# A change to a kernel

A Trainium2 kernel in Tile for eight cores. Each change is traced through the code before it is run; then its result is given, and at the end why.

## The reference

~~~python
import numpy as np
import jax
import jax.numpy as jnp
def _softmax(x, axis=-1):
    return jax.nn.softmax(x, axis=axis)
def _gelu(x):
    return jax.nn.gelu(x, approximate=True)
def _silu(x):
    return jax.nn.silu(x)
def _sigmoid(x):
    return jax.nn.sigmoid(x)
def _layernorm(x, axis=-1, eps=1e-05):
    m = jnp.mean(x, axis=axis, keepdims=True)
    v = jnp.var(x, axis=axis, keepdims=True)
    return (x - m) / jnp.sqrt(v + eps)
def _scatter_add(tgt, idx, src, axis=0):
    return tgt.at[idx].add(src)
def _segment_sum(src, seg, n):
    return jax.ops.segment_sum(src, seg, n)
kernel_name = 'mk_adj_resnorm_d2_adj_r2_957858'
def setup_float32(seed: int=0):
    np.random.seed(seed)
    _w = jnp.asarray
    def _rec_inputs():
        import jax
        import jax.numpy as jnp
        _gk = jax.random.key(0)
        x = -0.000125 + 0.9999 * jax.random.normal(jax.random.fold_in(_gk, 1), (16, 512, 512), jnp.float32)
        _a = jax.random.bernoulli(jax.random.fold_in(_gk, 2), 0.00390625, (16, 512, 512))
        _a = jnp.logical_or(_a, jnp.swapaxes(_a, -1, -2))
        _a = jnp.logical_or(_a, jnp.eye(512, dtype=bool))
        _af = _a.astype(jnp.float32)
        _af = _af * jax.random.uniform(jax.random.fold_in(_gk, 3), (16, 512, 512), jnp.float32, 0.05, 0.999994)
        adj = _af
        return (x, adj)
    x, adj = _rec_inputs()
    def _L0_gnn_setup():
        import jax, jax.numpy as jnp
        import numpy as np
        B, N, H, E = (64, 256, 512, 4)
        BN_EPS = 1e-05
        key = jax.random.key(0)
        ks = jax.random.split(key, 6)
        x = jax.random.normal(ks[0], (B, N, H), dtype=jnp.float32)
        adj = jax.random.uniform(ks[1], (B, N, N), dtype=jnp.float32)
        stdv = 1.0 / np.sqrt(H)
        expert_w = jax.random.uniform(ks[2], (E, H, H), minval=-stdv, maxval=stdv, dtype=jnp.float32)
        r_std = 1.0 / np.sqrt(H)
        router_w = jax.random.uniform(ks[3], (H, E), minval=-r_std, maxval=r_std, dtype=jnp.float32)
        router_b = jax.random.uniform(ks[4], (E,), minval=-r_std, maxval=r_std, dtype=jnp.float32)
        bn_gamma = jnp.ones((E, H), dtype=jnp.float32)
        bn_beta = jnp.zeros((E, H), dtype=jnp.float32)
        return {'x': x, 'adj': adj, 'router_w': router_w, 'router_b': router_b, 'expert_w': expert_w, 'bn_gamma': bn_gamma, 'bn_beta': bn_beta}
    _L0_gnn_all = _L0_gnn_setup()
    _L0_gnn_in = {k: v for k, v in _L0_gnn_all.items() if k in ('router_w', 'router_b', 'expert_w', 'bn_gamma', 'bn_beta')}
    del _L0_gnn_all
    def _L1_gnn_setup():
        import jax, jax.numpy as jnp
        import numpy as np
        NUM_HEADS = 16
        key = jax.random.key(0)
        ks = jax.random.split(key, 7)
        B, N, D = (16, 256, 512)
        return {'x': jax.random.normal(ks[0], (B, N, D), dtype=jnp.float32), 'spatial_encoding': jax.random.normal(ks[1], (B, N, N), dtype=jnp.float32), 'edge_encoding': jax.random.normal(ks[2], (B, N, N), dtype=jnp.float32), 'Wq': jax.random.normal(ks[3], (D, D), dtype=jnp.float32) * D ** (-0.5), 'Wk': jax.random.normal(ks[4], (D, D), dtype=jnp.float32) * D ** (-0.5), 'Wv': jax.random.normal(ks[5], (D, D), dtype=jnp.float32) * D ** (-0.5), 'Wo': jax.random.normal(ks[6], (D, D), dtype=jnp.float32) * D ** (-0.5)}
    _L1_gnn_all = _L1_gnn_setup()
    _L1_gnn_in = {k: v for k, v in _L1_gnn_all.items() if k in ('Wq', 'Wk', 'Wv', 'Wo')}
    del _L1_gnn_all
    return {'x': x, 'adj': adj, 'L0_gnn_router_w': _L0_gnn_in['router_w'], 'L0_gnn_router_b': _L0_gnn_in['router_b'], 'L0_gnn_expert_w': _L0_gnn_in['expert_w'], 'L0_gnn_bn_gamma': _L0_gnn_in['bn_gamma'], 'L0_gnn_bn_beta': _L0_gnn_in['bn_beta'], 'L1_gnn_Wq': _L1_gnn_in['Wq'], 'L1_gnn_Wk': _L1_gnn_in['Wk'], 'L1_gnn_Wv': _L1_gnn_in['Wv'], 'L1_gnn_Wo': _L1_gnn_in['Wo']}
def reference_float32(x, adj, L0_gnn_router_w, L0_gnn_router_b, L0_gnn_expert_w, L0_gnn_bn_gamma, L0_gnn_bn_beta, L1_gnn_Wq, L1_gnn_Wk, L1_gnn_Wv, L1_gnn_Wo):
    import jax
    import jax.numpy as jnp
    def _L0_gnn_ref(x, adj, router_w, router_b, expert_w, bn_gamma, bn_beta):
        import jax, jax.numpy as jnp
        import numpy as np
        B, N, H, E = (64, 256, 512, 4)
        BN_EPS = 1e-05
        scores = x.mean(axis=1) @ router_w + router_b
        top1 = jnp.argmax(scores, axis=-1)
        n_exp = expert_w.shape[0]
        W = expert_w[top1]
        support = jnp.einsum('bnh,bhk->bnk', x, W)
        out = jnp.einsum('bnm,bmk->bnk', adj, support)
        s = jax.ops.segment_sum(out.sum(axis=1), top1, num_segments=n_exp)
        ss = jax.ops.segment_sum((out * out).sum(axis=1), top1, num_segments=n_exp)
        cnt = jax.ops.segment_sum(jnp.ones_like(top1, dtype=out.dtype), top1, num_segments=n_exp) * out.shape[1]
        cnt = jnp.maximum(cnt, 1.0)[:, None]
        mean = s / cnt
        var = ss / cnt - mean * mean
        m = mean[top1][:, None, :]
        inv = jax.lax.rsqrt(var[top1][:, None, :] + BN_EPS)
        y = (out - m) * inv * bn_gamma[top1][:, None, :] + bn_beta[top1][:, None, :]
        return jax.nn.relu(y)
    def _L1_gnn_ref(x, spatial_encoding, edge_encoding, Wq, Wk, Wv, Wo):
        import jax, jax.numpy as jnp
        import numpy as np
        NUM_HEADS = 16
        B, N, D = x.shape
        H = NUM_HEADS
        hd = D // H
        scale = D ** (-0.5)
        def split_heads(t):
            return t.reshape(B, N, H, hd).transpose(0, 2, 1, 3)
        q = split_heads(x @ Wq.T)
        k = split_heads(x @ Wk.T)
        v = split_heads(x @ Wv.T)
        bias = (spatial_encoding + edge_encoding)[:, None]
        a = jnp.einsum('bhnd,bhmd->bhnm', q, k) * scale + bias
        row_nonzero = jnp.any(a != 0, axis=-1, keepdims=True)
        a = jnp.where(row_nonzero, a, -jnp.inf)
        p = jax.nn.softmax(a, axis=-1)
        p = jnp.where(jnp.isnan(p), 0.0, p)
        o = jnp.einsum('bhnm,bhmd->bhnd', p, v)
        o = o.transpose(0, 2, 1, 3).reshape(B, N, D)
        return o @ Wo.T
    x = _layernorm(x + _L0_gnn_ref(x, adj, L0_gnn_router_w, L0_gnn_router_b, L0_gnn_expert_w, L0_gnn_bn_gamma, L0_gnn_bn_beta), axis=-1)
    x = _layernorm(x + _L1_gnn_ref(x, adj, adj, L1_gnn_Wq, L1_gnn_Wk, L1_gnn_Wv, L1_gnn_Wo), axis=-1)
    return x
_drawn_inputs = setup_float32
def setup_float32(seed=0):
    import zlib
    import numpy as np
    out = dict(_drawn_inputs(seed))
    spreads = {'L0_gnn_bn_gamma': (1.0, 0.2), 'L0_gnn_bn_beta': (0.0, 0.1)}
    factors = {'L1_gnn_Wq': 3.478, 'L1_gnn_Wk': 3.484}
    for name, (base, spread) in spreads.items():
        noise = np.random.default_rng([zlib.crc32(name.encode()), seed]).standard_normal(out[name].shape)
        drawn = base * np.exp(spread * noise) if base else spread * noise
        out[name] = jnp.asarray(drawn.astype(out[name].dtype))
    for name, factor in factors.items():
        out[name] = (out[name] * factor).astype(out[name].dtype)
    return out
def setup_inputs():
    return {k: jnp.asarray(v).astype(jnp.bfloat16) for k, v in setup_float32(0).items()}
def reference(**inputs):
    out = reference_float32(**{k: v.astype(jnp.float32) for k, v in inputs.items()})
    return jax.tree.map(lambda v: v.astype(jnp.bfloat16), out)
~~~

## The kernel

This version passes the check below. Parts that the changes do not touch are left out, as marked.

~~~python
import contextlib
from collections import deque
import numpy as np
import concourse.bass as bass
from concourse import mybir
from concourse.kernels.custom_comms.operand import get_peer_info
from concourse.libnrt import ArmIdentity
F32 = mybir.dt.float32
BF16 = mybir.dt.bfloat16
I32 = mybir.dt.int32
AF = mybir.ActivationFunctionType
ALU = mybir.AluOpType
AX = mybir.AxisListType
PE = mybir.EngineType.PE
POOL = mybir.EngineType.Pool
ACT = mybir.EngineType.Activation
DVE = mybir.EngineType.DVE
SP = mybir.EngineType.SP
NB = 2
N = 512
D = 512
T = 4
NE = 4
NH = 16
HD = 32
BN_EPS = 1e-5
LN_EPS = 1e-5
LMID = 10.0
LDEV = 50.0
NG = 2 * T + 2
ADJ2 = 36.0
QK = 64.0
G_QK = 24
GROUPS = [list(range(8))]
def input_shard_spec():
    return {
        "x": (("core_a", "core_b", "hbm"), None, None),
        "adj": (("core_a", "core_b", "hbm"), None, None),
    }
def kernel(tc, ins, outs):
    nc = tc.nc
    x, adj, out = ins["x"], ins["adj"], outs[0]
    pid = nc.sync.partition_id()
    ident_np = np.eye(128, dtype=np.float32)
    sel_np = np.zeros((128, 16), np.float32)
    for p in range(128):
        sel_np[p, p % 8] = 1.0
    sel_np[0:8, 8] = 1.0
    sel_np[8:16, 9] = 1.0
    sel_np[:, 10:14] = np.arange(4)[None, :]
    ident_d = nc.inline_tensor(ident_np, "ident_f32")
    sel_d = nc.inline_tensor(sel_np, "sel_f32")
    pa_of = {}
    for k in range(128):
        a = ArmIdentity(k, n=128)
        pa_of[a.logical] = a.pa
    with contextlib.ExitStack() as st:
        cp = st.enter_context(tc.sbuf_pool(name="const", bufs=1))
        wp = st.enter_context(tc.sbuf_pool(name="work", bufs=1))
        pp = st.enter_context(tc.sbuf_pool(name="probs", bufs=2))
        sp = st.enter_context(tc.sbuf_pool(name="small", bufs=2))
        ps = st.enter_context(tc.psum_pool(name="ps", bufs=5))
        po = st.enter_context(tc.psum_pool(name="po", bufs=2))
        pf = st.enter_context(tc.psum_pool(name="pf", bufs=1))
        def bank(dt=F32):
            return ps.tile([128, 512 if dt == F32 else 1024], dt, name="s", tag="s")
        def olbank(dt=F32):
            return po.tile([128, 512 if dt == F32 else 1024], dt, name="ol", tag="ol")
        def fbank():
            return pf.tile([128, 512], F32, name="f", tag="f")
        ms = contextlib.ExitStack()
        st.enter_context(ms)
        ms.enter_context(tc.manual_schedule(engines={PE, ACT, DVE, SP}))
        nc.scalar.preload_act_table_set("natural_log_exp_and_others")
        xn = [wp.tile([128, T, D], BF16, name=f"xn{b}", tag=f"A{b}") for b in range(NB)]
        an = [wp.tile([128, T, N], BF16, name=f"an{b}", tag=f"B{b}") for b in range(NB)]
        identf = cp.tile([128, 128], F32, name="identf")
        self32 = cp.tile([128, 16], F32, name="self32")
        rwb = cp.tile([128, T, NE], BF16, name="rwb")
        rbb = cp.tile([128, NE], BF16, name="rbb")
        gb = cp.tile([32, 128], BF16, name="gb")
        wraw = {}
        def load_w(w):
            wraw[w] = wp.tile([128, T, D], BF16, name=f"raw{w}", tag=f"R{w}")
            nc.sync.dma_start(out=wraw[w][:], in_=ins[f"L1_gnn_{w}"][:, :].rearrange("(t p) h -> p t h", p=128))
        nc.scalar.dma_start(out=identf[:], in_=ident_d[:, :])
        for b in range(NB):
            xv = x[b].rearrange("(t p) d -> p t d", p=128)
            av_ = adj[b].rearrange("(t p) m -> p t m", p=128)
            for dst, src in ((an[b], av_), (xn[b], xv)):
                if b == 0:
                    for i in range(2):
                        nc.sync.dma_start(out=dst[:, 2 * i : 2 * i + 2, :], in_=src[:, 2 * i : 2 * i + 2, :])
                else:
                    nc.sync.dma_start(out=dst[:], in_=src)
        for w in ("Wq", "Wk", "Wv"):
            load_w(w)
        nc.scalar.dma_start(out=rwb[:], in_=ins["L0_gnn_router_w"][:, :].rearrange("(t p) e -> p t e", p=128))
        nc.scalar.dma_start(out=rbb[:], in_=ins["L0_gnn_router_b"][:].partition_broadcast(128))
        nc.gpsimd.dma_start(out=self32[:], in_=sel_d[:, :])
        nc.gpsimd.dma_start(out=gb[0:16, :], in_=ins["L0_gnn_bn_gamma"][:, :].rearrange("e (t k) -> (e t) k", k=128))
        nc.gpsimd.dma_start(out=gb[16:32, :], in_=ins["L0_gnn_bn_beta"][:, :].rearrange("e (t k) -> (e t) k", k=128))
        warm = cp.tile([128, 512], BF16, name="warm")
        nc.vector.memset(warm[:], 0.0)
        def warm_pe(n, mk=fbank, w=None):
            w = mk() if w is None else w
            for _ in range(n):
                nc.tensor.matmul(w[:], lhsT=warm[:, 0:128], rhs=warm[:], start=True, stop=True)
        warm_pe(6)
        ones_f = cp.tile([128, 128], F32, name="ones_f")
        nc.vector.memset(ones_f[:], 1.0)
        ones32 = cp.tile([128, 32], BF16, name="ones32")
        nc.vector.memset(ones32[:], 1.0)
        head32 = cp.tile([128, 32], BF16, name="head32")
# ... lines 115 to 117 left out
        inv_d = cp.tile([128, 1], BF16, name="inv_d")
        nc.vector.memset(inv_d[:], 1.0 / D)
        eps = cp.tile([128, 1], F32, name="eps")
        nc.vector.memset(eps[:], LN_EPS)
        identb = cp.tile([128, 128], BF16, name="identb")
        nc.vector.tensor_copy(identb[:], identf[:])
        rwf = cp.tile([128, T, NE], F32, name="rwf")
        nc.vector.tensor_copy(rwf[:], rwb[:])
        def rsqrt_ln(dst, src):
            nc.scalar.activation(dst, src, AF.Ln, bias=eps[:])
        def rsqrt_exp(dst):
            nc.scalar.activation(dst, dst, AF.Exp, scale=-0.5)
        def rsqrt_eps(dst, src):
            rsqrt_ln(dst, src)
            rsqrt_exp(dst)
        xT = [wp.tile([128, T, N], BF16, name=f"xT{b}", tag=f"X{b}") for b in range(NB)]
        aT = [wp.tile([128, T, N], BF16, name=f"aT{b}", tag=f"D{b}") for b in range(NB)]
        eT = [wp.tile([128, T, N], BF16, name=f"eT{b}") for b in range(NB)]
        oT = [wp.tile([128, T, N], BF16, name=f"oT{b}", tag=f"Z{b}") for b in range(NB)]
        tT = [wp.tile([128, T, N], BF16, name=f"tT{b}", tag=f"F{b}") for b in range(NB)]
        wsel = [wp.tile([128, T, D], BF16, name=f"wsel{b}", tag=f"C{b}") for b in range(NB)]
        ST = cp.tile([128, NB, T, 2], F32, name="ST")
        xs = cp.tile([128, NB, T], F32, name="xs")
        sc = cp.tile([1, NB, NE], F32, name="sc")
        oh1 = cp.tile([1, NB, NE], F32, name="oh1")
        oh = cp.tile([128, NB, NE], F32, name="oh")
        idx = cp.tile([1, NB], I32, name="idx")
        iota = self32[:, 10:14]
        def transpose4(src, outs_, t_outer):
            order = [(t, h) for t in range(T) for h in range(T)] if t_outer else [(t, h) for h in range(T) for t in range(T)]
            for t, h in order:
                nc.tensor.transpose(
                    outs_[h][:, t * 128 : (t + 1) * 128], src[:, t, h * 128 : (h + 1) * 128], identb[:]
                )
        def x_transpose(b):
            tps = [bank(BF16), olbank(BF16), olbank(BF16), bank(BF16)]
            transpose4(xn[b], tps, False)
            for h in range(T):
                nc.scalar.activation(xT[b][:, h, :], tps[h][:, 0:512], AF.Copy, accum_out=xs[:, b, h : h + 1])
        def adj_transpose(b):
            tps = [bank(BF16), olbank(BF16), bank(BF16), olbank(BF16)]
            transpose4(an[b], tps, b == 0)
            for m in range(T):
                if m % 2 and b == 0:
                    nc.scalar.activation(aT[b][:, m, :], tps[m][:, 0:512], AF.Copy)
                else:
                    nc.vector.tensor_copy(aT[b][:, m, :], tps[m][:, 0:512])
        def route(b):
# ... lines 166 to 173 left out
            mx = sp.tile([1, 1], F32, name="mx")
            nc.vector.tensor_reduce(mx[:], sc[:, b, :], axis=AX.X, op=ALU.max)
            pen = sp.tile([1, NE], F32, name="pen")
            nc.vector.tensor_scalar(pen[:], sc[:, b, :], mx[:], 4.0, op0=ALU.is_lt, op1=ALU.mult)
            nc.vector.tensor_tensor(pen[:], pen[:], iota[0:1, :], op=ALU.add)
            mi = sp.tile([1, 1], F32, name="mi")
# ... lines 180 to 188 left out
        def agg(b, hs=range(T), extra_dve=None):
            for h in hs:
                tps = bank()
                for m in range(T):
                    nc.tensor.matmul(
                        tps[:], lhsT=xn[b][:, m, h * 128 : (h + 1) * 128], rhs=aT[b][:, m, :],
                        start=m == 0, stop=m == T - 1,
                    )
                nc.vector.tensor_copy(tT[b][:, h, :], tps[:])
                if extra_dve:
                    extra_dve(h)
        def expert(b, extra_act=None, extra_dve=None):
            for k in range(T):
                ops = bank()
                for h in range(T):
                    nc.tensor.matmul(
# ... lines 205 to 207 left out
                bs = sp.tile([128, 6], F32, name="bs")
# ... lines 209 to 215 left out
        rsw = {w: cp.tile([128, T], F32, name=f"rs{w}") for w in ("Wq", "Wk", "Wv")}
        def row_mean(w, t):
            junk = sp.tile([128, D], BF16, name="junk")
            nc.scalar.activation(junk[:], wraw[w][:, t, :], AF.Copy, scale=1.0 / D, accum_out=rsw[w][:, t : t + 1])
        def center(w, t):
            nc.vector.tensor_scalar(wraw[w][:, t, :], wraw[w][:, t, :], rsw[w][:, t : t + 1], None, op0=ALU.subtract)
        goodp = cp.tile([128, NG], F32, name="goodp")
        lacc = cp.tile([128, 256], F32, name="lacc")
        nc.gpsimd.memset(lacc[:], 0.0)
        aq = [wp.tile([128, 7, 1, N], BF16, name=f"aq{b}", tag=["G3", "G2"][b]) for b in range(NB)]
        def adj_square(b):
            for m in range(T):
                nc.gpsimd.tensor_tensor(aq[b][:, m, 0, :], aT[b][:, m, :], aT[b][:, m, :], op=ALU.mult)
        def adj_guard():
# ... lines 230 to 238 left out
            arow = cp.tile([128, 2 * T], F32, name="arow")
# ... lines 240 to 244 left out
        def exp_adj(b):
            for h in range(2):
                nc.scalar.activation(eT[b][:, 2 * h : 2 * h + 2], aT[b][:, 2 * h : 2 * h + 2], AF.Exp, scale=2.0)
        adj_transpose(0)
        adj_square(0)
# ... lines 250 to 258 left out
        for t in range(T):
            row_mean("Wq", t)
        agg(1, range(0, 2), extra_dve=lambda h: center("Wq", h))
        route(1)
        exp_adj(1)
        agg(1, range(2, 4), extra_dve=lambda h: center("Wq", h))
        for t in range(T):
            row_mean("Wk", t)
        def gsel_compute():
# ... lines 268 to 270 left out
            for b in range(NB):
                gtmp = sp.tile([128, 2, T, NE], F32, name="gtmp")
# ... lines 273 to 279 left out
        gbT = cp.tile([128, 2, NE, T], F32, name="gbT")
        gsel = cp.tile([128, 2, NB, T], F32, name="gsel")
# ... lines 282 to 286 left out
        ohs = cp.tile([16, NE], F32, name="ohs")
        nc.vector.tensor_scalar(ohs[:], oh[0:16, 0, :], self32[0:16, 8:9], None, op0=ALU.mult)
        nc.vector.scalar_tensor_tensor(ohs[:], oh[0:16, 1, :], self32[0:16, 9:10], ohs[:], op0=ALU.mult, op1=ALU.add)
        oha = cp.tile([128, NE], F32, name="oha")
        with tc.collective(replica_groups=GROUPS, shared_outs=[oha[:]], sems=1) as cc:
            (recv,) = cc.sems
            inc = cc.remote_dma_broadcast_einops(oha[:], ohs[:], remote_sem=recv, repeat="R p f -> S (R p) f")
            cc.wait_inc(recv, inc, acquire=[oha[:]])
        expert(0, extra_act=lambda k: row_mean("Wv", k), extra_dve=lambda k: center("Wk", k))
        expert(1, extra_dve=lambda k: k < 1 and center("Wv", k))
        wT = {w: wp.tile([128, T, D], BF16, name=f"wT{w}") for w in ("Wq", "Wk", "Wv", "Wo")}
        def transpose_w(w, act=(1, 3), tiles=range(T)):
            for h in tiles:
                tp = bank(BF16)
                for t in range(T):
                    nc.tensor.transpose(tp[:, t * 128 : (t + 1) * 128], wraw[w][:, t, h * 128 : (h + 1) * 128], identb[:])
                if h in act:
                    nc.scalar.activation(wT[w][:, h, :], tp[:, 0:512], AF.Copy)
                else:
                    nc.vector.tensor_copy(wT[w][:, h, :], tp[:, 0:512])
        transpose_w("Wo", act=range(T))
        sq = cp.tile([128, NB, T], F32, name="sq")
# ... lines 309 to 312 left out
        stm = cp.tile([16, 128], F32, name="stm")
        nc.vector.tensor_copy(stm[:], sps[0:16, 0:128])
        sta = cp.tile([128, 128], F32, name="sta")
# ... lines 316 to 319 left out
        match = cp.tile([128, NB], F32, name="match")
        mtmp = cp.tile([128, NB, NE], F32, name="mtmp")
# ... lines 322 to 331 left out
        cnt = cp.tile([128, NB], F32, name="cnt")
        rcnt = cp.tile([128, NB], F32, name="rcnt")
# ... lines 334 to 336 left out
        selm = cp.tile([128, NB, 8], F32, name="selm")
# ... lines 338 to 346 left out
        m2 = cp.tile([128, NB, T], F32, name="m2")
        mean = cp.tile([128, NB, T], F32, name="mean")
# ... lines 349 to 351 left out
        av = cp.tile([128, NB, T], F32, name="av")
        bv = cp.tile([128, NB, T], F32, name="bv")
        rsqrt_eps(av[:], m2[:])
        nc.vector.tensor_tensor(av[:], av[:], gsel[:, 0], op=ALU.mult)
        nc.vector.tensor_tensor(bv[:], mean[:], av[:], op=ALU.mult)
        nc.vector.tensor_tensor(bv[:], gsel[:, 1], bv[:], op=ALU.subtract)
        adj_guard()
        warm_pe(8, bank)
        full = slice(0, D)
        chunks = [
# ... lines 362 to 364 left out
        G = []
        ob = [wp.tile([128, T, D], BF16, name=f"ob{b}", tag=["RWv", "RWo"][b]) for b in range(NB)]
        oTn = [wp.tile([128, T, N], BF16, name=f"oTn{b}", tag=["RWq", "RWk"][b]) for b in range(NB)]
        zT = [wp.tile([128, T, N], BF16, name=f"zT{b}", tag=f"F{b}") for b in range(NB)]
        zs = [wp.tile([128, T, N], BF16, name=f"zs{b}", tag=f"C{b}") for b in range(NB)]
        qT = [wp.tile([128, T, N], BF16, name=f"qT{b}", tag=f"A{b}") for b in range(NB)]
        kT = [wp.tile([128, T, N], BF16, name=f"kT{b}", tag=f"B{b}") for b in range(NB)]
        V = [wp.tile([128, T, D], BF16, name=f"V{b}", tag=f"D{b}") for b in range(NB)]
        rstd = [cp.tile([128, T], F32, name=f"rstd{b}") for b in range(NB)]
        zq = {}
        ys = {}
        def y_tile(b, k):
            y = ys[b, k] = sp.tile([128, N], BF16, name="y", bufs=4)
            nc.scalar.activation(y[:], oT[b][:, k, :], AF.Relu, scale=av[:, b, k : k + 1], bias=bv[:, b, k : k + 1])
        for b in range(NB):
            zq[b] = wp.tile([128, 7, 1, N], BF16, name=f"zq{b}", tag=["G2", "G4"][b])[:, 0:T, 0]
        def y_tile2(b, k, eng):
            y = ys[b, k] = sp.tile([128, N], BF16, name="y", bufs=4)
            eng.tensor_scalar(
                y[:], oT[b][:, k, :], av[:, b, k : k + 1], bv[:, b, k : k + 1], op0=ALU.mult, op1=ALU.add
            )
            eng.tensor_scalar_max(y[:], y[:], 0.0)
        def z_tile(b, k, eng, eng2):
            eng.tensor_tensor(zT[b][:, k, :], ys.pop((b, k))[:], xT[b][:, k, :], op=ALU.add)
            if eng2 is not None:
                eng2.tensor_tensor(zq[b][:, k, :], zT[b][:, k, :], zT[b][:, k, :], op=ALU.mult)
        def stats_mm(b, f, ks=range(T), first=True, last=True):
            for k in ks:
                for t in range(T):
                    for i, src in enumerate((zT[b], zq[b])):
                        nc.tensor.matmul(
                            f[:, 2 * t + i : 2 * t + i + 1], lhsT=src[:, k, t * 128 : (t + 1) * 128],
                            rhs=inv_d[:], start=first and k == ks[0] and t == 0 and i == 0,
                            stop=last and k == ks[-1] and t == T - 1 and i == 1,
                        )
        mzs, vzs = {}, {}
        def stats_dve(b, f):
            mz = f[:, 0 : 2 * T].rearrange("p (t i) -> p t i", i=2)
            mc = mzs[b] = cp.tile([128, T], F32, name=f"mz{b}")
            nc.vector.tensor_copy(mc[:], mz[:, :, 0])
            vz = vzs[b] = cp.tile([128, T], F32, name=f"vz{b}")
            nc.vector.tensor_tensor(vz[:], mz[:, :, 0], mc[:], op=ALU.mult)
            nc.vector.tensor_tensor(vz[:], mz[:, :, 1], vz[:], op=ALU.subtract)
        rbc = [wp.tile([128, N], F32, name=f"rbc{b}")[:] for b in range(NB)]
        ksq = wp.tile([128, T, N], BF16, name="ksq", tag="F0")
        qsq = wp.tile([128, T, N], BF16, name="qsq", tag="X0")
        qk_max = cp.tile([128, 2], F32, name="qk_max")
        late_n = slice(256, N)
        def qk_square(d, w):
            src, dst, n = (qT, qsq, late_n) if w == "Wq" else (kT, ksq, slice(0, N))
            nc.gpsimd.tensor_tensor(dst[:, d, n], src[1][:, d, n], src[1][:, d, n], op=ALU.mult)
        def qk_norms(w, f):
            src, n = (qsq, late_n) if w == "Wq" else (ksq, slice(0, N))
            warm_pe(2, w=f)
            for d in range(T):
                nc.tensor.matmul(
                    f[32 * d : 32 * d + 32, n], lhsT=head32[:], rhs=src[:, d, n], start=True, stop=True
                )
        def qk_norm_max(w, f):
            n = late_n if w == "Wq" else slice(0, N)
            i = int(w == "Wq")
            nc.vector.tensor_reduce(qk_max[:, i : i + 1], f[:, n], axis=AX.X, op=ALU.max)
        def bcast_mm(b, f):
            for t in range(T):
                nc.tensor.transpose(
                    f[:, t * 128 : (t + 1) * 128], rstd[b][:, t : t + 1].to_broadcast([128, 128]), identf[:]
                )
        def bcast_post(b, f):
            nc.vector.tensor_copy(rbc[b], f[:])
        def zscale(b):
            for k in range(T):
                nc.gpsimd.tensor_tensor(zs[b][:, k, :], zT[b][:, k, :], rbc[b], op=ALU.mult)
        def qk_mm(b, d, w, f):
            for h in range(T):
                nc.tensor.matmul(
                    f[:], lhsT=wT[w][:, h, d * 128 : (d + 1) * 128], rhs=zT[b][:, h, :], start=h == 0, stop=h == T - 1
                )
        def qk_post(b, d, w, f, rb=None, n=slice(0, N)):
            dst = qT if w == "Wq" else kT
            nc.vector.tensor_tensor(dst[b][:, d, n], f[:, n], (rbc[b] if rb is None else rb)[:, n], op=ALU.mult)
        def v_mm(b, t, f):
            for h in range(T):
                nc.tensor.matmul(
                    f[:], lhsT=zT[b][:, h, t * 128 : (t + 1) * 128], rhs=wT["Wv"][:, h, :], start=h == 0, stop=h == T - 1
                )
        def v_post(b, t, f):
            nc.vector.tensor_scalar(V[b][:, t, :], f[:], rstd[b][:, t : t + 1], None, op0=ALU.mult)
        def wo_mm(b, t, f, ds=range(T), first=True, last=True):
            for d in ds:
                nc.tensor.matmul(
                    f[:], lhsT=oTn[b][:, d, t * 128 : (t + 1) * 128], rhs=wT["Wo"][:, d, :],
                    start=first and d == ds[0], stop=False if not last else d == ds[-1],
                )
        def res_mm(b, t, f):
            for k in range(T):
                nc.tensor.matmul(
                    f[:, k * 128 : (k + 1) * 128], lhsT=zs[b][:, k, t * 128 : (t + 1) * 128], rhs=identb[:],
                    start=k == 0, stop=False,
                )
        lnv = {}
        def ln_copy(b, t, f):
            z2 = lnv[b, t] = sp.tile([128, D], BF16, name="z2", bufs=4), sp.tile([128, 3], F32, name="mvt", bufs=4)
            nc.vector.tensor_copy(z2[0][:], f[:])
        def ln_stats(b, t, src=None):
            z2, mvt = lnv[b, t]
            bs = sp.tile([128, 6], F32, name="lbs")
            nc.vector.bn_stats(bs[:], z2[:])
            nc.vector.bn_aggr(mvt[:, 0:2], bs[:])
        def ln_act(b, t):
            mvt = lnv[b, t][1]
            rsqrt_eps(mvt[:, 2:3], mvt[:, 1:2])
        def ln_out(b, t, eng, cols=slice(0, D), pop=True):
            z2, mvt = lnv.pop((b, t)) if pop else lnv[b, t]
            eng.tensor_scalar(
                ob[b][:, t, cols], z2[:, cols], mvt[:, 0:1], mvt[:, 2:3], op0=ALU.subtract, op1=ALU.mult
            )
        outv = out[:, :, :].rearrange("(r b) (t p) c -> b p r t c", b=NB, p=128)
        def root_wait(arm, which, cc, recv):
            base = arm.logical - arm.logical % 8
            total = 0
            for s in range(1, 8):
                total += get_peer_info(pa_of[base + s], pa_of[base]).peer_dma_mask.bit_count()
            cc.wait_inc(recv, total * len(which), acquire=[G[i][:] for i in which])
        def send(i, cc, recv, wait=False):
            g = G[i]
            b, t0, nt, cols = chunks[i]
            for arm in tc.SwitchCoreId([POOL], n=128):
                r = arm.logical % 8
                root = pa_of[arm.logical - r]
                if r == 0:
                    cc.wait_entry_barrier(synchronizes=[g[:]])
                    if wait:
                        root_wait(arm, [i], cc, recv)
                else:
                    info = get_peer_info(arm.pa, root)
                    dst, src = g[:, r - 1], ob[b][:, t0 : t0 + nt, cols]
                    if nt > 1:
                        dst, src = dst.rearrange("p t c -> p (t c)"), src.rearrange("p t c -> p (t c)")
                    else:
                        dst, src = dst[:, 0], src[:, 0]
                    cc.remote_dma(
                        dst, src, remote_sem=recv, pid=info.peer_pid, routing_id=info.peer_routing_id,
                        dma_engine_mask=info.peer_dma_mask,
                    )
# ... lines 509 to 511 left out
        def receive(which, cc, recv):
            for arm in tc.SwitchCoreId([POOL], n=128):
                if arm.logical % 8 == 0:
                    root_wait(arm, which, cc, recv)
            store(which)
        def store(which):
            for i in which:
                b, t0, nt, cols = chunks[i]
                for t in range(nt):
                    nc.sync.dma_start(out=outv[b, :, 1:8, t0 + t, cols], in_=G[i][:, :, t], cond=pid == 0)
        plan, early, dve_jobs, act_jobs, rx_jobs = {}, {}, {}, {}, {}
        def run_pe(g):
            if g not in plan:
                warm_pe(2)
            for mm, post, mk in plan.pop(g, []):
                f = mk()
                mm(f)
                early.setdefault(g, []).append(lambda post=post, f=f: post(f, g))
        def run(jobs, g):
            for fn in jobs.pop(g, []):
                fn()
        def unit(g, mm, post, mk=fbank):
            plan.setdefault(g, []).append((mm, post, mk))
        def qk_unit(g, b, d, w, mk=fbank):
            unit(g, lambda f: qk_mm(b, d, w, f), lambda f, g: qk_post(b, d, w, f), mk)
        def v_unit(g, b, t, mk=fbank):
            unit(g, lambda f: v_mm(b, t, f), lambda f, g: v_post(b, t, f), mk)
        def act_rsqrt(g, dst, src):
            act_jobs.setdefault((g, 0), []).append(lambda: rsqrt_ln(dst, src))
            act_jobs.setdefault((g, 1), []).append(lambda: rsqrt_exp(dst))
        def wo_unit(g, b, t):
            def mm(f):
                res_mm(b, t, f)
                wo_mm(b, t, f, first=False)
            def post(f, g):
                ln_copy(b, t, f)
                if g == 30:
                    early.setdefault(g + 1, []).append(lambda: ln_stats(b, t))
                else:
                    dve_jobs.setdefault(g, []).append(lambda: ln_stats(b, t))
                mvt = lnv[b, t][1]
                act_rsqrt(g + 2, mvt[:, 2:3], mvt[:, 1:2])
                def finish():
                    ln_out(b, t, nc.vector)
                    cc = opened[0]
                    for i, (cb, t0, nt, _) in enumerate(chunks):
                        if (cb, t0 + nt - 1) == (b, t):
                            send(i, cc, cc.sems[i], wait=i == 0)
                            if i == 0:
                                rx_jobs.setdefault(g + 5, []).append(lambda: store([0]))
                                continue
                            rx_jobs.setdefault({23: 27, 26: 30}.get(g, len(groups) + (g == 30)), []).append(lambda i=i: receive([i], cc, cc.sems[i]))
                dve_jobs.setdefault(g + 2, []).append(finish)
            unit(g, mm, post)
        groups = []
        for q in range(T):
            for n0 in (0, 256):
                for m0 in (0, 2):
                    groups.append((0, n0, 256, q, range(m0, m0 + 2)))
        for n0, nw in ((0, 256), (256, 128), (384, 128)):
            for q in range(T):
                for m0 in range(0, T, 512 // nw):
                    groups.append((1, n0, nw, q, range(m0, m0 + 512 // nw)))
        pool_steps = range(18, 30)
        p2s, ols = {}, {}
        def scores(g):
            b, n0, nw, q, ms = groups[g]
            tiles = [bank() for _ in range(4)]
            for i, m in enumerate(ms):
                for j in range(4):
                    nc.tensor.matmul(
                        tiles[j][:, i * nw : (i + 1) * nw],
                        lhsT=kT[b][32 * j : 32 * j + 32, q, m * 128 : (m + 1) * 128],
                        rhs=qT[b][32 * j : 32 * j + 32, q, n0 : n0 + nw],
                        start=True, stop=True,
                    )
            return tiles
        def probs(g, tiles):
            b, n0, nw, q, ms = groups[g]
            nm = len(ms)
            p = pp.tile([128, 4, nm, nw], BF16, name="p", bufs=2)
            p2 = pp.tile([128, 4, nm, nw], BF16, name="p2", bufs=3)
            for j in range(4):
                nc.scalar.activation(
                    p[:, j], tiles[j][:].rearrange("p (a n) -> p a n", a=nm), AF.Exp, scale=float(D) ** -0.5
                )
                if j % 2:
                    shared = j == 3 and g in pool_steps
                    step = nm // 2 if shared else 2
                    for i in range(0, nm, step):
                        (nc.gpsimd if shared and i else nc.vector).tensor_tensor(
                            p2[:, j - 1 : j + 1, i : i + step], p[:, j - 1 : j + 1, i : i + step],
                            eT[b][:, ms[0] + i : ms[0] + i + step, n0 : n0 + nw]
                            .unsqueeze(1).to_broadcast([128, 2, step, nw]),
                            op=ALU.mult,
                        )
                run(act_jobs, (g, j))
                if j == 1:
                    run(early, g)
            p2s[g] = p2
        def pv(g):
            b, n0, nw, q, ms = groups[g]
            if ms[0] == 0:
                ols[b, n0, q] = olbank()
            ol = ols[b, n0, q]
            p2 = p2s.pop(g)
            for i, m in enumerate(ms):
                for j in range(4):
                    h = 4 * q + j
                    nc.tensor.matmul(
                        ol[32 * j : 32 * j + 32, 0:nw], lhsT=V[b][:, m, h * 32 : h * 32 + 32], rhs=p2[:, j, i, :],
                        start=m == 0, stop=False,
                    )
                for j in range(4):
                    nc.tensor.matmul(
                        ol[32 * j : 32 * j + 32, nw : 2 * nw], lhsT=ones32[:], rhs=p2[:, j, i, :],
                        start=False, stop=m == T - 1,
                    )
        def ends_block(g):
            return 0 <= g and groups[g][4][-1] == T - 1
        lns = {}
        def norm_ln(g):
            b, n0, nw, q, ms = groups[g]
            ol = ols[b, n0, q]
            ln = sp.tile([128, nw], F32, name="ln", bufs=4)[:]
            lns[g] = ln, sp.tile([128, nw], F32, name="lr")
            nc.scalar.activation(ln, ol[:, nw : 2 * nw], AF.Ln, scale=float(np.exp(-LMID)))
        def norm_exp(g):
            ln, lr = lns[g]
            nc.scalar.activation(lr[:], ln, AF.Exp, scale=-1.0)
        def norm_mul(g):
            b, n0, nw, q, ms = groups[g]
            ol = ols.pop((b, n0, q))
            ln, lr = lns.pop(g)
            nc.vector.scalar_tensor_tensor(
                oTn[b][:, q, n0 : n0 + nw], ol[:, 0:nw], float(np.exp(-LMID)), lr[:], op0=ALU.mult, op1=ALU.mult
            )
            if g >= G_QK:
                return
            l4 = sp.tile([128, nw], F32, name="l4", bufs=2)
            nc.gpsimd.tensor_tensor(l4[:], ln, ln, op=ALU.mult)
            nc.gpsimd.tensor_tensor(lacc[:, 0:nw], lacc[:, 0:nw], l4[:], op=ALU.add)
        flag = cp.tile([1, NG], F32, name="flag")
        flags = cp.tile([1, 8, NG], F32, name="flags")
        nbad = cp.tile([1, 1], I32, name="nbad")
        lmx = cp.tile([128, 2], F32, name="lmx")
        def flag_check():
            nc.vector.tensor_reduce(lmx[:, 0:1], lacc[:], axis=AX.X, op=ALU.max)
            nc.vector.tensor_tensor(lmx[:, 1:2], qk_max[:, 0:1], qk_max[:, 1:2], op=ALU.mult)
            nc.vector.tensor_scalar(goodp[:, NG - 2 : NG - 1], lmx[:, 0:1], LDEV**2, None, op0=ALU.is_le)
            nc.vector.tensor_scalar(goodp[:, NG - 1 : NG], lmx[:, 1:2], QK**2 * D, None, op0=ALU.is_le)
        def flag_mm(f):
            warm_pe(3, w=f)
            nc.tensor.matmul(f[0:1, 0 : NG], lhsT=ones_f[:, 0:1], rhs=goodp[:], start=True, stop=True)
        def flag_post(f):
            nc.vector.tensor_copy(flag[:], f[0:1, 0 : NG])
            flag_inc.append(flag_bcast(opened[0]))
        flag_inc = []
        def flag_bcast(cc):
            return cc.remote_dma_broadcast_einops(
                flags[:], flag[:], remote_sem=cc.sems[len(G)], repeat="R p f -> S p R f"
            )
        def flag_recv(cc, inc):
            cc.wait_inc(cc.sems[len(G)], inc, acquire=[flags[:]])
            total = sp.tile([1, 1], F32, name="total")
            nc.vector.tensor_reduce(total[:], flags[:].rearrange("p r f -> p (r f)"), axis=AX.X, op=ALU.add)
            nc.vector.tensor_scalar(nbad[:], total[:], -1.0, 8.0 * 128 * (NG), op0=ALU.mult, op1=ALU.add)
        def slow_path():
            scale = float(D) ** -0.5
            for b in range(NB):
                ad = wp.tile([128, T, N], BF16, name=f"ad{b}", tag=f"eT{b}")
                nc.sync.dma_start(out=ad[:], in_=adj[b].rearrange("(t p) m -> p t m", p=128))
                for t in range(T):
                    rows = slice(t * 128, (t + 1) * 128)
                    for q in range(T):
                        ol = olbank()
                        for j in range(4):
                            h = 4 * q + j
                            sps_ = bank()
                            nc.tensor.matmul(
                                sps_[:], lhsT=qT[b][32 * j : 32 * j + 32, q, rows], rhs=kT[b][32 * j : 32 * j + 32, q, :],
                                start=True, stop=True,
                            )
                            a = sp.tile([128, N], F32, name="slow_a", bufs=1)
                            nc.vector.scalar_tensor_tensor(
                                a[:], sps_[:], 0.5 * scale, ad[:, t, :], op0=ALU.mult, op1=ALU.add
                            )
                            mm = sp.tile([128, 4], F32, name="slow_m")
# ... lines 700 to 705 left out
                            nc.vector.tensor_scalar(mm[:, 1:2], mm[:, 0:1], -2.0, None, op0=ALU.mult)
                            nc.scalar.activation(a[:], a[:], AF.Exp, scale=2.0, bias=mm[:, 1:2], accum_out=mm[:, 3:4])
                            nc.vector.reciprocal(mm[:, 3:4], mm[:, 3:4])
                            nc.vector.tensor_tensor(mm[:, 3:4], mm[:, 3:4], mm[:, 2:3], op=ALU.mult)
                            pn = sp.tile([128, N], BF16, name="slow_p", tag="y", bufs=4)
                            nc.vector.tensor_scalar(pn[:], a[:], mm[:, 3:4], None, op0=ALU.mult)
                            pt = bank(BF16)
                            for m in range(T):
                                nc.tensor.transpose(
                                    pt[:, m * 128 : (m + 1) * 128], pn[:, m * 128 : (m + 1) * 128], identb[:]
                                )
                            pT = sp.tile([128, N], BF16, name="slow_pT", tag="junk")
# ... lines 718 to 732 left out
            with tc.collective(replica_groups=GROUPS, shared_outs=[g[:] for g in G], sems=1) as cc:
                for i in range(len(G)):
                    send(i, cc, cc.sems[0])
                receive(range(len(G)), cc, cc.sems[0])
        col = contextlib.ExitStack()
        opened = []
        for k in range(3):
            y_tile(0, k)
        y_tile2(0, 3, nc.vector)
        fk, fq, f = olbank(), olbank(), fbank()
        def square(k):
            nc.scalar.activation(zq[0][:, k, :], zT[0][:, k, :], AF.Square)
        def kq0_mm(k):
            for w, dst in (("Wk", fk), ("Wq", fq)):
                nc.tensor.matmul(dst[:], lhsT=wT[w][:, k, 0:128], rhs=zT[0][:, k, :], start=k == 3, stop=k == 2)
        z_tile(0, 3, nc.vector, nc.gpsimd)
        z_tile(0, 0, nc.vector, nc.vector)
        y_tile(1, 0)
        z_tile(0, 1, nc.vector, None)
        square(1)
        y_tile(1, 1)
        z_tile(0, 2, nc.vector, nc.vector)
        y_tile(1, 2)
        kq0_mm(3)
        kq0_mm(0)
        stats_mm(0, f, [0], last=False)
        kq0_mm(1)
        stats_mm(0, f, [3, 1], first=False, last=False)
        stats_mm(0, f, [2], first=False)
        kq0_mm(2)
        stats_dve(0, f)
        rsqrt_eps(rstd[0][:], vzs[0][:])
        fv0 = bank()
        v_mm(0, 0, fv0)
        fb = bank()
        bcast_mm(0, fb)
        fk1 = fbank()
        qk_mm(0, 1, "Wk", fk1)
        lo, hi = slice(0, 256), slice(256, 512)
        nc.scalar.activation(rbc[0][:, lo], fb[:, lo], AF.Copy)
        nc.scalar.activation(V[0][:, 0, :], fv0[:], AF.Copy, scale=rstd[0][:, 0:1])
        nc.scalar.activation(rbc[0][:, hi], fb[:, hi], AF.Copy)
        qk_post(0, 0, "Wk", fk, n=lo)
        qk_post(0, 0, "Wq", fq, n=lo)
        s0 = scores(0)
        qk_post(0, 0, "Wk", fk, n=hi)
        qk_post(0, 1, "Wk", fk1)
        early[0] = [lambda: qk_post(0, 0, "Wq", fq, n=hi)]
        y_tile2(1, 3, nc.gpsimd)
        for k in range(T):
            z_tile(1, k, nc.gpsimd, nc.gpsimd)
        zscale(0)
        def stats_post(f, g):
            stats_dve(1, f)
            act_jobs.setdefault((g + 1, 0), []).append(lambda: rsqrt_ln(rstd[1][:], vzs[1][:]))
            act_jobs.setdefault((g + 1, 1), []).append(lambda: rsqrt_exp(rstd[1][:]))
        v_unit(0, 0, 1)
        qk_unit(1, 0, 1, "Wq")
        v_unit(2, 0, 2)
        v_unit(3, 0, 3)
        qk_unit(4, 0, 2, "Wk")
        qk_unit(5, 0, 2, "Wq")
        unit(6, lambda f: stats_mm(1, f), stats_post, bank)
        qk_unit(6, 0, 3, "Wk")
        unit(8, lambda f: bcast_mm(1, f), lambda f, g: bcast_post(1, f), bank)
        qk_unit(8, 0, 3, "Wq")
        dve_jobs[9] = [lambda: zscale(1)]
        for g, t in ((7, 0), (9, 1), (18, 2), (19, 3)):
            v_unit(g, 1, t)
        for d, g in enumerate((10, 12, 14, 16)):
            for i, w in enumerate(("Wk", "Wq")):
                qk_unit(g + i, 1, d, w)
                dve_jobs.setdefault(g + i, []).append(lambda d=d, w=w: qk_square(d, w))
        for g, w in ((24, "Wk"), (25, "Wq")):
            unit(g, lambda f, w=w: qk_norms(w, f), lambda f, g, w=w: qk_norm_max(w, f))
        dve_jobs.setdefault(27, []).append(flag_check)
        unit(28, flag_mm, lambda f, g: flag_post(f))
        for g, b, t in ((20, 0, 0), (21, 0, 1), (22, 0, 2), (23, 0, 3), (26, 1, 0), (27, 1, 1), (30, 1, 2)):
            wo_unit(g, b, t)
        pv_steps = {3: (), 4: (1, 2), 19: (), 20: (17, 18)}
        last = len(groups) - 1
        for g in range(last + 1):
            if g == 10:
                for i, (_, _, nt, cols) in enumerate(chunks):
                    G.append(wp.tile([128, 7, nt, cols.stop - cols.start], BF16, name=f"G{i}"))
                cc = col.enter_context(
                    tc.collective(
                        replica_groups=GROUPS, shared_outs=[*(g_[:] for g_ in G), flags[:]], sems=len(G) + 1,
                        alternate_barrier_sems=True,
                    )
                )
                opened.append(cc)
            tiles = scores(g) if g else s0
            ended = None
            for i in pv_steps.get(g, (g - 2,) if g >= 2 else ()):
                pv(i)
                if ends_block(i):
                    ended = i
                    act_jobs.setdefault((g, 1), []).append(lambda: norm_ln(ended))
                    act_jobs.setdefault((g, 2), []).append(lambda: norm_exp(ended))
            run_pe(g)
            probs(g, tiles)
            if ended is not None:
                norm_mul(ended)
            run(dve_jobs, g)
            run(rx_jobs, g)
        pv(last - 1)
        norm_ln(last - 1)
        norm_exp(last - 1)
        run(act_jobs, (last + 1, 0))
        run(act_jobs, (last + 1, 1))
        norm_mul(last - 1)
        run(rx_jobs, last + 1)
        run(dve_jobs, last + 1)
        tail = bank()
        res_mm(1, 3, tail)
        wo_mm(1, 3, tail, ds=range(0, 1), first=False, last=False)
# ... lines 850 to 855 left out
        lnv[1, 3] = tail, sp.tile([128, 3], F32, name="mvt", bufs=4)
        ln_stats(1, 3)
        ln_act(1, 3)
        run(rx_jobs, last + 2)
        assert not plan and not early and not act_jobs and not dve_jobs and not rx_jobs
        for i in (5, 6):
            ln_out(1, 3, nc.vector, chunks[i][3], pop=False)
            send(i, cc, cc.sems[i])
        flag_recv(cc, flag_inc[0])
        for i in (5, 6):
            receive([i], cc, cc.sems[i])
        col.close()
        ms.close()
        bad = nc.values_load(nbad[:], min_val=0, max_val=8 * 128 * (NG))
        with tc.If(bad > 0, preferred_fallthrough_block=False):
            slow_path()
~~~

## The check

Each version is built for the chip and then run in the instruction-level simulator with its race detector on. The run must end, and the outputs must be finite and agree with the reference within bounds. A version can fail by a data race, a semaphore race, a deadlock, NaN or inf, wrong values, a read of memory that it has not written, or a refusal by the build. The simulator fills memory that was never written with NaN and refuses most reads of bytes that still belong to an earlier tile. Tile gives a tile its slot at its first write; tiles of one tag take their slots in the order in which the code first writes them, while other ready work may be reordered; a deadlock over slots is found when the kernel is built.

## Change 1, to the kernel above

~~~diff
--- before.py
+++ after.py
@@ -59,11 +59,12 @@
         wp = st.enter_context(tc.sbuf_pool(name="work", bufs=1))
         pp = st.enter_context(tc.sbuf_pool(name="probs", bufs=2))
         sp = st.enter_context(tc.sbuf_pool(name="small", bufs=2))
-        ps = st.enter_context(tc.psum_pool(name="ps", bufs=5))
         po = st.enter_context(tc.psum_pool(name="po", bufs=2))
         pf = st.enter_context(tc.psum_pool(name="pf", bufs=1))
+        ps_stack = st.enter_context(contextlib.ExitStack())
+        ps = [ps_stack.enter_context(tc.psum_pool(name="ps", bufs=5))]
         def bank(dt=F32):
-            return ps.tile([128, 512 if dt == F32 else 1024], dt, name="s", tag="s")
+            return ps[0].tile([128, 512 if dt == F32 else 1024], dt, name="s", tag="s")
         def olbank(dt=F32):
             return po.tile([128, 512 if dt == F32 else 1024], dt, name="ol", tag="ol")
         def fbank():
@@ -576,7 +577,8 @@
         p2s, ols = {}, {}
         def scores(g):
             b, n0, nw, q, ms = groups[g]
-            tiles = [bank() for _ in range(4)]
+            pair = ps[1].tile([128, 2, 512], F32, name="s2")
+            tiles = [pair[:, 0], pair[:, 1], bank()[:], bank()[:]]
             for i, m in enumerate(ms):
                 for j in range(4):
                     nc.tensor.matmul(
@@ -585,16 +587,18 @@
                         rhs=qT[b][32 * j : 32 * j + 32, q, n0 : n0 + nw],
                         start=True, stop=True,
                     )
-            return tiles
+            return pair[:], tiles[2], tiles[3]
         def probs(g, tiles):
             b, n0, nw, q, ms = groups[g]
             nm = len(ms)
             p = pp.tile([128, 4, nm, nw], BF16, name="p", bufs=2)
             p2 = pp.tile([128, 4, nm, nw], BF16, name="p2", bufs=3)
-            for j in range(4):
-                nc.scalar.activation(
-                    p[:, j], tiles[j][:].rearrange("p (a n) -> p a n", a=nm), AF.Exp, scale=float(D) ** -0.5
-                )
+            for e, j in enumerate((1, 2, 3)):
+                if e:
+                    dst, src = p[:, j], tiles[e].rearrange("p (a n) -> p a n", a=nm)
+                else:
+                    dst, src = p[:, 0:2].rearrange("p h a n -> p h (a n)"), tiles[0]
+                nc.scalar.activation(dst, src, AF.Exp, scale=float(D) ** -0.5)
                 if j % 2:
                     shared = j == 3 and g in pool_steps
                     step = nm // 2 if shared else 2
@@ -605,7 +609,7 @@
                             .unsqueeze(1).to_broadcast([128, 2, step, nw]),
                             op=ALU.mult,
                         )
-                run(act_jobs, (g, j))
+                run(act_jobs, (g, e))
                 if j == 1:
                     run(early, g)
             p2s[g] = p2
@@ -774,6 +778,10 @@
         nc.scalar.activation(rbc[0][:, hi], fb[:, hi], AF.Copy)
         qk_post(0, 0, "Wk", fk, n=lo)
         qk_post(0, 0, "Wq", fq, n=lo)
+        ps_stack.close()
+        ps[:] = [
+            ps_stack.enter_context(tc.psum_pool(name="ps1", bufs=3)), ps_stack.enter_context(tc.psum_pool(name="ps2", bufs=1))
+        ]
         s0 = scores(0)
         qk_post(0, 0, "Wk", fk, n=hi)
         qk_post(0, 1, "Wk", fk1)
~~~

### Trace

1. The hunks, in order.
 - Hunk 1: the PSUM pool `ps` (5 slots of one bank) moves after `po` and `pf`, into `ps_stack`. `bank()` now takes from `ps[0]`.
 - Hunk 2: `scores` takes a two-bank tile `s2` from `ps[1]` plus two `bank()` tiles.
 - Hunk 3: `scores` returns three views. `probs` does three Exp activations, `enumerate((1, 2, 3))`, the first covering heads 0 and 1.
 - Hunk 4: `act_jobs` is keyed by `e` (0, 1, 2) instead of `j` (0 to 3). `run(early, g)` still hangs on `j == 1`.
 - Hunk 5: before `scores(0)`, `ps_stack` is closed, and `ps1` (3 slots) and `ps2` (1 slot) are opened.

2. PSUM space. Before the close: 2 (`po`) + 1 (`pf`) + 5 (`ps`) = 8 banks. After it: 2 + 1 + 3 + 1 × 2 = 8, since `[128, 2, 512]` F32 is 4096 bytes per partition. The Trainium skill gives 8 banks of 2 KiB, so both states fit exactly. `ps` was the last PSUM pool opened, so closing it takes the top of the stack.

3. Does anything still read a tile of the closed `ps`? The live ones near the close are `fv0` and `fb`. `fv0` is read by `nc.scalar.activation(V[0][:, 0, :], fv0[:], ...)`, and `fb` by the two `rbc[0]` copies; all three are written above `ps_stack.close()`. The later posts use `fk`, `fq` (`olbank`) and `fk1` (`fbank`). None belongs to `ps`. The first writes to the new banks must wait for those ACT reads, which need only earlier PE work, so no cycle forms there.

4. Legality of the pair tile. Each matmul writes `pair[:, 0]` or `pair[:, 1]` over at most `nw` columns: 256 × 2 or 128 × 4 fill 512 F32, one bank per head. The four row tiles 32*j therefore still go to four separate banks. The first Exp reads `[128, 2, 512]` across two banks; the Trainium skill's page on advanced engine details says TRN2 allows reading several PSUM banks with one instruction. The destination `p[:, 0:2]`, rearranged `p h a n -> p h (a n)`, is `[128, 2, 512]` in both group shapes, because `nm * nw` is 512 and `a`, `n` are contiguous. Shapes agree and the SBUF write is ordinary.

5. Index mapping. The returned tuple is (pair, tile 2, tile 3). `e=0, j=1` reads the pair; `e=1, j=2` reads `tiles[1]`, which is head 2; `e=2, j=3` reads `tiles[2]`, head 3. The multiplies at `j=1` and `j=3` read `p[:, 0:2]` and `p[:, 2:4]`, both written by then. The heads line up.

6. Can slots deadlock? At g=6, `scores(6)` takes the pair and two of the three `ps1` slots, and the statistics unit takes the third. `scores(7)` needs the pair, freed by the first Exp of group 6, and two `ps1` slots, freed by that group's other Exps. ACT's Exps of group 6 need only `scores(6)`, plus `p` slots freed by DVE and Pool. At g=8 the broadcast unit is the same case. At the end, `tail` takes one slot after the last Exps. Each wait points to older work, so this closes without a hang. `slow_path` is partly left out; its printed lines take `bank()` tiles one after another.

7. Which `act_jobs` keys are used? `act_rsqrt` and `stats_post` use (g, 0) and (g, 1); the block norms use (g, 1) and (g, 2). With `e` in 0 to 2 every key is popped, so no job is stranded and the final `assert` holds. The order relative to `early` did change, though. Formerly at `j=1` the code ran `act_jobs[(g, 0)]` (at j=0), then `act_jobs[(g, 1)]`, then `early[g]`. Now at `e=0, j=1` it runs `act_jobs[(g, 0)]`, then `early[g]`, and only at `e=1` does it run `act_jobs[(g, 1)]`.

8. Does any `early[g]` job read what `act_jobs[(g, 1)]` writes? Block norms: `norm_ln` and `norm_exp` write `ln` and `lr`, read by `norm_mul` after `probs`; unaffected. LayerNorm: `act_rsqrt(g + 2, ...)` is consumed by `finish` in `dve_jobs[g + 2]`, run after `probs(g + 2)`; unaffected. `early[31]` holds `ln_stats(1, 2)`, while its rsqrt belongs to step 32; also fine. Remaining is `rstd[1]`.

9. Tracing `rstd[1]`. `unit(6, lambda f: stats_mm(1, f), stats_post, bank)` puts `stats_post` into `early[6]`. Run at g=6, it does `stats_dve(1, f)` and registers
 - `act_jobs.setdefault((g + 1, 0), ...)` with `rsqrt_ln(rstd[1][:], vzs[1][:])`, that is (7, 0);
 - `act_jobs.setdefault((g + 1, 1), ...)` with `rsqrt_exp(rstd[1][:])`, that is (7, 1).

 The loop `for g, t in ((7, 0), (9, 1), (18, 2), (19, 3)): v_unit(g, 1, t)` places batch 1, token tile 0 at g=7. `run_pe(7)` issues its matmuls and appends `v_post(1, 0, f)` to `early[7]`. That post is `tensor_scalar(V[b][:, t, :], f[:], rstd[b][:, t : t + 1], None, op0=ALU.mult)`.

10. `probs(7)` by hand after the change:
 - e=0, j=1: Exp of the pair, the `p2` multiply, then `run(act_jobs, (7, 0))`: `rstd[1] = Ln(var + eps)`.
 - Same trip, `j == 1`: `run(early, 7)`: `V[1][:, 0, :] = f * rstd[1][:, 0:1]`.
 - e=1, j=2: `run(act_jobs, (7, 1))`: `rstd[1] = Exp(-0.5 * rstd[1])`.

 Before the change the Exp at j=1 preceded `early[7]`, so `v_post` got the finished value. Tile keeps program order on these bytes: `v_post` waits for the Ln, and the Exp waits for `v_post`'s read. There is thus no race and no unwritten byte, but the scale is Ln(var + eps) instead of its inverse square root.

11. How large is the error? `z` is a unit-scale `x` plus a ReLU of a normalised term, so the variance is moderately above 1; at 1.3, for illustration, the Ln is about 0.26 where the inverse root is about 0.88. Keys 0 to 127 of batch 1 then carry wrongly scaled values for all heads. A quarter of the keys feeds every query, and the logits are sharpened by the 3.478 and 3.484 factors, so the attention sum and output shift visibly. Values stay finite. The guards test `lacc`, `qk_max` and adjacency flags, none of which contains V, so nothing here sends the run to `slow_path`; that path is described by q, k and the same V anyway.

12. Other readers of `rstd[1]`: `bcast_mm(1, f)` at g=8 comes after the Exp, and `v_post` at 9, 18 and 19 likewise. Only tile 0 is hit. `early[0]` holds a `qk_post` on `rbc[0]`, already complete.

13. Weighing. Pool replacement, two-bank read and slot counts close on the printed lines. The reordering of `early[7]` ahead of `act_jobs[(7, 1)]` is certain on every schedule, because it is fixed in program order. The forecast is finite but wrong values in the batch 1 output.

Verdict before the run: it gives wrong values (chance of passing: 4 in 100).

### Result

The version gave wrong values.

~~~text
AssertionError: relative error 9.165214e-02 > 2e-2
assert 0.09165214025189386 < 0.02
~~~

## Trying a fix

Steps 7, 9 and 10 found this fault. The relative error 0.0917 against 0.02 fits `V[1][:, 0, :]` scaled by the unfinished `rstd[1]`. A repair has to put `run(early, g)` back after `act_jobs[(g, 1)]`; its own condition does so for every unit.

~~~diff
--- before.py
+++ after.py
@@ -611,5 +611,5 @@
                         )
                 run(act_jobs, (g, e))
-                if j == 1:
+                if e == 1:
                     run(early, g)
             p2s[g] = p2
~~~

At `e == 1` the jobs of (7, 1) have written the finished root before `v_post` reads it. The posts stay between the two `p2` multiplies on DVE, since `j == 2` has none, so slots are released in the same DVE order. Slot counts do not change, and the bank count stays at 8. What remains is a second value fault or race hidden by the first, which the printed lines do not suggest. Chance of passing: 93 in 100.

The patched version passed the check.

The pass confirms the cause, and the patch cures it; the patched version was not run on a chip. The posts again follow `act_jobs[(g, 1)]` in every group and keep their place among the DVE instructions. Nothing of the change is given up, neither the pair tile nor the three activations. The words "has to" in the try are too strong: moving `v_unit(7, 1, 0)` to a later step would also mend this read, but not the order in general; no run tested that.

## Why change 1 failed

The deciding rule is that Tile keeps dependencies in the order in which the code writes them, so a read placed before the last write gets the value from before that write, which is finite here. Before the change both key 0 and key 1 were run by the trip `j == 1`, ahead of `early`, which protected `v_post`. A chip executing the failing version's order would compute the same wrong scale (not run).

The trace in hindsight. The forecast was right, and steps 7, 9 and 10 decided it. One remark in step 3 is false as worded: the ACT reads need more than earlier PE work, because the copy of `fv0` also reads `rstd[0][:, 0:1]`, which earlier DVE and ACT work makes. That work is older than the close too, so the step's conclusion stands. Step 6 names Pool among the engines that free `p` slots for group 6, which is false there: the slot comes from group 4, and `pool_steps` begins at 18, so only DVE reads it. The conclusion of that step is not changed by this. Recounts agree: 2 + 1 + 5 and 2 + 1 + 3 + 2 both give 8 banks; the pair is 4096 bytes; `nm * nw` is 512 in both shapes; Ln 1.3 is about 0.26 and 1.3 to the power -0.5 about 0.88. The variance 1.3 in step 11 was an illustration, not a measurement. Step 6 left part of `slow_path` unseen, and step 11's remark that it uses the same V rests on lines that are not printed. The patched version keeps the pair tile, the pool swap and the two-bank read, so the check accepts what steps 2 to 6 concluded of them. Its run showed no second fault.

To carry over. When a loop with jobs hooked to its trips is merged or renumbered, list for each hook which jobs ran before it and after it, and check every value that a hooked job reads against the trip that finishes it, and every value that it overwrites against the trip that last reads it.
